# A change to a kernel

A Trainium2 kernel in raw Bass. Each change is traced through the code before it is run; then its result is given, and at the end why.

## The inputs

The reference program's inputs, by name, type and shape:

~~~text
L0_attn_x: float32 [1, 4096, 256]
L0_attn_Wq: float32 [256, 256]
L0_attn_bq: float32 [256]
L0_attn_Wk: float32 [256, 256]
L0_attn_bk: float32 [256]
L0_attn_Wv: float32 [256, 256]
L0_attn_bv: float32 [256]
L0_attn_Wo: float32 [256, 256]
L0_attn_bo: float32 [256]
L0_ffn_w1_w: float32 [1024, 256]
L0_ffn_w1_s: float32 [1024]
L0_ffn_w2_w: float32 [1024, 256]
L0_ffn_w2_s: float32 [1024]
L0_ffn_h1_w: float32 [1024, 1024]
L0_ffn_h1_s: float32 [1024]
L0_ffn_h2_w: float32 [1024, 1024]
L0_ffn_h2_s: float32 [1024]
L0_ffn_w3_w: float32 [256, 1024]
L0_ffn_w3_s: float32 [256]
~~~

## The kernel

This version passes the check below. Parts that the changes do not touch are left out, as marked.

~~~python
import concourse.bass as bass
from concourse import mybir
from contextlib import ExitStack
import numpy as np
F32 = mybir.dt.float32
F32R = mybir.dt.float32r
BF16 = mybir.dt.bfloat16
ACT = mybir.ActivationFunctionType
ALU = mybir.AluOpType
AX = mybir.AxisListType
P = 128
T = 4096
D = 256
DH = D // P
HEADS = 16
HD = D // HEADS
CH = 512
NCH = T // CH
TPC = CH // P
NT = T // P
QUAD = 4
NQUAD = HEADS // QUAD
F = 1024
FK = F // P
VW = HD + 1
VROW = HEADS * VW + (32 - VW)
PARTS = 3
TERMS = [(0, 0), (0, 1), (1, 0), (1, 1), (0, 2), (2, 0)]
SROWS = HD * len(TERMS)
TURN = -1
TURN_LAG = 4
SLACK = 28 * CH
FIRST_EARLY = 3
FIRST_AHEAD = 4
RING_R = 4
RING_K = 3
RING_P = 4
MASKED = -1e30
EPS = 1e-5
def project(nc, block, keep, io, qp_d, kp_d, v_d, front):
    PAIRS = 2
    NU = PAIRS * NCH
    BUFS = 3
    SLOTS = 3
    with ExitStack() as ctx:
        def sb(name, shape, dt=F32):
            return ctx.enter_context(nc.sbuf_tensor("pr_" + name, shape, dt))
        def sem(name):
            return keep.enter_context(nc.semaphore("pr_" + name))
        w = [sb(f"w{a}", [P, DH, D]) for a in "qkv"]
        bias = sb("bias", [P, 2 * PAIRS])
        xt = sb("xt", [P, BUFS, DH, CH])
        cos = sb("cos", [P, BUFS, CH])
        sin = sb("sin", [P, BUFS, CH])
        lin = sb("lin", [P, 2, 2, CH])
        t1 = sb("t1", [P, 2, 2, CH])
        t2 = sb("t2", [P, 2, CH])
        full = sb("full", [P, 2, 2, CH])
        rest = sb("rest", [P, 2, 2, CH])
        parts = sb("parts", [P, SLOTS, PARTS, 2, CH], BF16)
        vals = sb("vals", [P, 2, 2, HEADS, VW])
        main_ps = [ctx.enter_context(nc.psum_tensor(f"pr_main{i}", [P, CH], F32)) for i in range(4)]
        v_ps = [ctx.enter_context(nc.psum_tensor(f"pr_v{i}", [P, 2, D], F32)) for i in range(2)]
        w_loaded = [sem(f"w{a}_loaded") for a in "qkv"]
        bias_loaded = sem("bias_loaded")
        x_loaded = [sem(f"x_loaded{u}") for u in range(BUFS)]
        cos_loaded = [sem(f"cos_loaded{u}") for u in range(BUFS)]
        sin_loaded = [sem(f"sin_loaded{u}") for u in range(BUFS)]
        v_ones = sem("v_ones")
        main_ready = sem("main_ready")
        lin_ready = sem("lin_ready")
        t1_ready = sem("t1_ready")
        t2_ready = sem("t2_ready")
        full_ready = sem("full_ready")
        hi_ready = sem("hi_ready")
        rest_ready = sem("rest_ready")
        mid_ready = sem("mid_ready")
        parts_ready = sem("parts_ready")
        parts_stored = [sem(f"parts_stored{s}") for s in range(SLOTS)]
        v_ready = sem("v_ready")
        v_taken = sem("v_taken")
        v_stored = [sem(f"v_stored{s}") for s in range(2)]
        def load_weight(queue, i, name):
            queue.dma_start(w[i][:, :, :], io[name].rearrange("(c p) o -> p c o", p=P)).then_inc(w_loaded[i], 16)
        def load(queue, n):
            u = n % BUFS
            queue.dma_start(xt[:, u, :, :], io["xT"][n]).then_inc(x_loaded[u], 16)
            queue.dma_start(cos[:, u, :], io["cos"][n]).then_inc(cos_loaded[u], 16)
            queue.dma_start(sin[:, u, :], io["sin"][n]).then_inc(sin_loaded[u], 16)
        @block.tensor
        def _(pe):
            def main(g):
                n, m = divmod(g, PAIRS)
                if m == 0:
                    pe.wait_ge(x_loaded[n % BUFS], 16 * (n // BUFS + 1))
                if n == 0:
                    pe.wait_ge(w_loaded[m], 16)
                for half in range(2):
                    if g >= 2:
                        pe.wait_ge(lin_ready, 2 * (g - 2) + half + 1)
                        pe.wait_ge(t2_ready, 2 * (g - 2) + half + 1)
                    bank = main_ps[2 * (g % 2) + half]
                    for c in range(DH):
                        last = nc.tensor.matmul(bank[:, :], w[m][:, c, half * P:(half + 1) * P], xt[:, n % BUFS, c, :],
                                                start=(c == 0), stop=(c == DH - 1))
                    last.then_inc(main_ready, 1)
            def values(n, i):
                if n == 0 and i == 0:
                    pe.wait_ge(w_loaded[2], 16)
                if n > 0:
                    pe.wait_ge(v_taken, 2 * (n - 1) + i + 1)
                for j in range(2):
                    tile = slice((2 * i + j) * P, (2 * i + j + 1) * P)
                    for c in range(DH):
                        last = nc.tensor.matmul(v_ps[i][:, j, :], xt[:, n % BUFS, c, tile], w[2][:, c, :],
                                                start=(c == 0), stop=(c == DH - 1))
                last.then_inc(v_ready, 1)
            for g in range(NU):
                main(g)
                values(*divmod(g, PAIRS))
        @block.scalar
        def _(act):
            def linear(g):
                m = g % PAIRS
                for half in range(2):
                    act.wait_ge(main_ready, 2 * g + half + 1)
                    if g >= 2:
                        act.wait_ge(t1_ready, 2 * (g - 2) + half + 1)
                    nc.scalar.activation(lin[:, g % 2, half, :], main_ps[2 * (g % 2) + half][:, :], ACT.Identity,
                                         bias=bias[:, 2 * m + half:2 * m + half + 1]).then_inc(lin_ready, 1)
            def take_values(n, i):
                if n == 0:
                    act.wait_ge(v_ones, 1)
                else:
                    act.wait_ge(v_stored[i], 32 * n)
                act.wait_ge(v_ready, 2 * n + i + 1)
                nc.scalar.activation(vals[:, i, :, :, 0:HD], v_ps[i][:, :, :].rearrange("p j (h d) -> p j h d", d=HD), ACT.Copy
                                     ).then_inc(v_taken, 1)
            load_weight(act, 0, "WqT")
            act.dma_start(bias[:, :], io["bias"]).then_inc(bias_loaded, 16)
            act.dma_start(cos[:, 0, :], io["cos"][0]).then_inc(cos_loaded[0], 16)
            act.dma_start(sin[:, 0, :], io["sin"][0]).then_inc(sin_loaded[0], 16)
            for n in range(1, BUFS):
                load(act, n)
            act.wait_ge(bias_loaded, 16)
            linear(0)
            for g in range(NU + 1):
                if g + 1 < NU:
                    linear(g + 1)
                if g < NU:
                    take_values(*divmod(g, PAIRS))
                    act.wait_ge(full_ready, 2 * g + 2)
                    if g >= SLOTS:
                        act.wait_ge(parts_stored[g % SLOTS], 16 * 2 * (g // SLOTS))
                    nc.scalar.activation(parts[:, g % SLOTS, 0, :, :], full[:, g % 2, :, :], ACT.Copy).then_inc(hi_ready, 1)
                if g >= 1:
                    act.wait_ge(rest_ready, g)
                    nc.scalar.activation(parts[:, (g - 1) % SLOTS, 1, :, :], rest[:, (g - 1) % 2, :, :], ACT.Copy
                                         ).then_inc(mid_ready, 1)
                n, m = divmod(g, PAIRS)
                if m == 1 and 1 <= n and n - 1 + BUFS < NCH:
                    act.wait_ge(v_ready, 2 * n)
                    act.wait_ge(t1_ready, 2 * PAIRS * n)
                    act.wait_ge(t2_ready, 2 * PAIRS * n)
                    load(act, n - 1 + BUFS)
        @block.gpsimd
        def _(pool):
            nc.gpsimd.memset(vals[:, :, :, :, :], 1.0).then_inc(v_ones, 1)
            nc.gpsimd.memset(front.vq[:, NT * QUAD * VW:], 0.0).then_inc(front.pad_ready, 1)
            for g in range(NU):
                n, m = divmod(g, PAIRS)
                if m == 0:
                    pool.wait_ge(cos_loaded[n % BUFS], 16 * (n // BUFS + 1))
                for half in range(2):
                    pool.wait_ge(lin_ready, 2 * g + half + 1)
                    if g >= 2:
                        pool.wait_ge(full_ready, 2 * (g - 2) + half + 1)
                    nc.gpsimd.tensor_tensor(t1[:, g % 2, half, :], lin[:, g % 2, half, :], cos[:, n % BUFS, :], ALU.mult
                                            ).then_inc(t1_ready, 1)
        @block.vector
        def _(dve):
            dve.wait_ge(bias_loaded, 16)
            for g in range(NU + 2):
                n, m = divmod(g, PAIRS)
                if g < NU:
                    if m == 0:
                        dve.wait_ge(sin_loaded[n % BUFS], 16 * (n // BUFS + 1))
                    for half in range(2):
                        dve.wait_ge(lin_ready, 2 * g + half + 1)
                        if g >= 1:
                            dve.wait_ge(full_ready, 2 * (g - 1) + 2 - half)
                        nc.vector.scalar_tensor_tensor(out=t2[:, half, :], in0=main_ps[2 * (g % 2) + half][:, :],
                                                       scalar=bias[:, 2 * m + half:2 * m + half + 1], in1=sin[:, n % BUFS, :],
                                                       op0=ALU.add, op1=ALU.mult).then_inc(t2_ready, 1)
                if 1 <= g <= NU:
                    dve.wait_ge(hi_ready, g)
                    if g >= 3:
                        dve.wait_ge(parts_ready, g - 2)
                    nc.vector.tensor_tensor(rest[:, (g - 1) % 2, :, :], full[:, (g - 1) % 2, :, :], parts[:, (g - 1) % SLOTS, 0, :, :],
                                            ALU.subtract).then_inc(rest_ready, 1)
                if g < NU:
                    dve.wait_ge(t2_ready, 2 * g + 2)
                    for half, op in enumerate((ALU.subtract, ALU.add)):
                        dve.wait_ge(t1_ready, 2 * g + half + 1)
                        nc.vector.tensor_tensor(full[:, g % 2, half, :], t1[:, g % 2, half, :], t2[:, 1 - half, :], op
                                                ).then_inc(full_ready, 1)
                if 2 <= g:
                    dve.wait_ge(mid_ready, g - 1)
                    nc.vector.tensor_tensor(parts[:, (g - 2) % SLOTS, 2, :, :], rest[:, (g - 2) % 2, :, :],
                                            parts[:, (g - 2) % SLOTS, 1, :, :], ALU.subtract).then_inc(parts_ready, 1)
        @block.sync
        def _(sp):
            sp.dma_start(xt[:, 0, :, :], io["xT"][0]).then_inc(x_loaded[0], 16)
            load_weight(sp, 2, "WvT")
            load_weight(sp, 1, "WkT")
            for dst, src in ((front.ident32, "ident"), (front.mask32, "mask"), (front.causal, "causal")):
                sp.dma_start(dst[:, :], io[src]).then_inc(front.consts_loaded, 16)
            sp.dma_start(front.kst[SROWS:SROWS + PARTS, :, :].rearrange("p h t -> p (h t)").bitcast(F32), io["ones"]).then_inc(front.ones_loaded, 16)
            for g in range(NU):
                n, m = divmod(g, PAIRS)
                early = n - 2
                if 0 <= early < FIRST_EARLY:
                    if m == 0:
                        for slot in range(SLOTS):
                            sp.wait_ge(parts_stored[slot], 16 * 2 * len(range(slot, PAIRS * (early + 1), SLOTS)))
                    front.load_first(sp, qp_d, kp_d, early, range(m, len(TERMS), PAIRS))
                sp.wait_ge(parts_ready, g + 1)
                for half in range(2):
                    sp.dma_start((qp_d, kp_d)[m].rearrange("a (p f) n t -> f p a n t", f=2)[half, :, :, n, :],
                                 parts[:, g % SLOTS, :, half, :]).then_inc(parts_stored[g % SLOTS], 16)
                sp.wait_ge(v_taken, g + 1)
                for j in range(2):
                    sp.dma_start(v_d[:, :, n, 2 * m + j, :].rearrange("q p e -> p q e"),
                                 vals[:, m, j, :, :].rearrange("p (q h) e -> p q (h e)", q=NQUAD)
                                 ).then_inc(v_stored[m], 16)
            for s in range(SLOTS):
                sp.wait_ge(parts_stored[s], 16 * 2 * len(range(s, NU, SLOTS)))
            for i in range(2):
                sp.wait_ge(v_stored[i], 32 * NCH)
    return dict(lin_ready=(lin_ready, 2 * NU), t2_ready=(t2_ready, 2 * NU), v_taken=(v_taken, 2 * NCH),
                v_stored0=(v_stored[0], 32 * NCH), v_stored1=(v_stored[1], 32 * NCH))
def attend_plan():
    blocks = []
    for quad in range(NQUAD):
        blocks += [(quad, c) for c in (range(NCH) if quad % 2 == 0 else reversed(range(NCH)))]
    units = [(n, i, h, s) for n, (_, c) in enumerate(blocks) for i in range(TPC) for h in range(QUAD) for s in range(c + 1)]
    groups = [(n, j) for n, (_, c) in enumerate(blocks) for j in range(TPC * (c + 1))]
    last_unit = {x[0]: k for k, x in enumerate(units)}
    turn_after = {min(k + TURN_LAG, len(units) - 1): n for n, k in last_unit.items()}
    rows = []
    for k, x in enumerate(units):
        rows.append(x)
        if k in turn_after:
            rows.append((turn_after[k], TURN, 0, 0))
    return blocks, rows, groups
def row_width(c, i, s):
    return CH if s < c else (i + 1) * P
def key_start(c, j):
    return max(0, j * P - c * CH)
def rows_before_keys(blocks, rows, groups):
    turn_at = {n: r for r, (n, i, _, _) in enumerate(rows) if i == TURN}
    size = [QUAD * TPC * (c * CH + (TPC + 1) * P // 2) for _, c in blocks]
    total = sum(size)
    before, r, row_cols, key_cols, start = [], 0, 0, 0, 0
    for n, j in groups:
        c = blocks[n][1]
        for h in range(QUAD):
            if (j, h) == (0, 0):
                start = key_cols
            rise = size[n + 1] if n + 1 < NQUAD * NCH else 0
            lead = size[n] + (key_cols - start) * (rise - size[n]) // size[n]
            if blocks[n][0] not in (0, NQUAD - 1):
                lead = max(size)
            goal = min(total, key_cols + lead + SLACK)
            while r < len(rows) and (row_cols < goal or rows[r][1] == TURN):
                m, i, _, s = rows[r]
                row_cols += 0 if i == TURN else row_width(blocks[m][1], i, s)
                r += 1
            assert r > turn_at[n]
            before.append(r)
            key_cols += CH - key_start(c, j)
    assert r == len(rows)
    return before
def attend(nc, block, keep, io, qp_d, kp_d, v_d, max_d, o_d, front, prep, projected):
    blocks, rows, groups = attend_plan()
    before = rows_before_keys(blocks, rows, groups)
    NB = len(blocks)
    NG = len(groups)
    last_row = {n: r for r, (n, i, _, _) in enumerate(rows) if i != TURN}
    turn_at = {n: r for r, (n, i, _, _) in enumerate(rows) if i == TURN}
    last_group = {n: g for g, (n, _) in enumerate(groups)}
    out_after = {min(g + 1, NG - 1): n for n, g in last_group.items()}
    diagonal_at = [r for r, (n, i, _, s) in enumerate(rows) if i != TURN and s == blocks[n][1]]
    diagonal = {r: k for k, r in enumerate(diagonal_at)}
    MR = PARTS * QUAD * TPC
    PREP_QUAD = NQUAD - 1
    prep_block = blocks.index((PREP_QUAD, NCH - 1))
    rows_done = min(g for g in range(NG) if before[QUAD * g + QUAD - 1] == len(rows))
    with ExitStack() as ctx:
        def sb(name, shape, dt=F32):
            return ctx.enter_context(nc.sbuf_tensor("at_" + name, shape, dt))
        def sem(name):
            return keep.enter_context(nc.semaphore("at_" + name))
        qst = [front.qst, sb("q_stack1", [P, NCH, QUAD, CH], BF16)]
        kst = [front.kst, sb("k_stack1", [P, QUAD, T], BF16)]
        vq = [front.vq, sb("values1", [P, NT * QUAD * VW + 32 - VW])]
        probs = sb("probs", [P, RING_P, QUAD, CH])
        outs = sb("outs", [P, 2, CH])
        ident32, mask32, masked = front.ident32, front.mask32, front.masked
        ident = sb("ident", [P, P], BF16)
        mask = sb("mask", [P, P], BF16)
        causal = front.causal
        segmax = sb("segmax", [P, 2, QUAD * TPC, NCH])
        negmax = sb("negmax", [P, QUAD * TPC])
        maxrest = sb("maxrest", [P, QUAD * TPC])
        maxparts = sb("maxparts", [P, 2, PARTS, QUAD * TPC], BF16)
        maxrows = sb("maxrows", [MR, 2, P], BF16)
        row_ps = [ctx.enter_context(nc.psum_tensor(f"at_row{i}", [P, CH], F32)) for i in range(RING_R)]
        key_ps = [ctx.enter_context(nc.psum_tensor(f"at_key{i}", [P, CH], F32)) for i in range(RING_K)]
        o_ps = ctx.enter_context(nc.psum_tensor("at_o", [P, CH], F32))
        consts_ready = sem("consts_ready")
        pad_ready = sem("pad_ready")
        ones_loaded = [front.ones_loaded, sem("ones_loaded1")]
        first_loaded = front.first_loaded
        stacks_loaded = [sem(f"stacks_loaded{q}") for q in range(NQUAD)]
        values_loaded = [sem(f"values_loaded{q}") for q in range(NQUAD)]
        rows_ready = sem("rows_ready")
        rows_taken = sem("rows_taken")
        split = sem("split")
        maxparts_ready = sem("maxparts_ready")
        max_spilled = sem("max_spilled")
        max_stored = [sem(f"max_stored{i}") for i in range(4)]
        keys_ready = sem("keys_ready")
        probs_ready = sem("probs_ready")
        probs_used = sem("probs_used")
        out_taken = sem("out_taken")
        out_stored = [sem(f"out_stored{i}") for i in range(2)]
        @block.gpsimd
        def _(pool):
            def load(u, quad):
                q_v = qp_d.rearrange("a (q h d) n t -> a q d h n t", q=NQUAD, d=HD)
                k_v = kp_d.rearrange("a (q h d) n t -> a q d h (n t)", q=NQUAD, d=HD)
                start = 6 if quad == 1 else last_group[(quad - 1) * NCH - 1] + 1
                for r, (qa, ka) in enumerate(TERMS):
                    part = slice(r * HD, (r + 1) * HD)
                    for h in range(QUAD):
                        pool.wait_ge(probs_used, start + 7 * (QUAD * r + h) // 2)
                        pool.dma_start(qst[u][part, :, h, :], q_v[qa, quad, :, h]).then_inc(stacks_loaded[quad], 16)
                        pool.dma_start(kst[u][part, h, :], k_v[ka, quad, :, h]).then_inc(stacks_loaded[quad], 16)
            def load_values(u, quad):
                pool.dma_start(vq[u][:, 0:NT * QUAD * VW], v_d[quad].rearrange("p n i e -> p (n i e)")
                               ).then_inc(values_loaded[quad], 16)
            for i in range(2):
                pool.wait_ge(*projected[f"v_stored{i}"])
            load_values(0, 0)
            nc.gpsimd.memset(vq[1][:, NT * QUAD * VW:], 0.0).then_inc(pad_ready, 1)
            for quad in range(1, NQUAD):
                load(quad % 2, quad)
                load_values(quad % 2, quad)
            pool.wait_ge(probs_used, last_group[PREP_QUAD * NCH - 1] + 1)
            prep.fill(pool)
            prep.inverse_root(pool, 0)
        @block.sync
        def _(sp):
            def store_max(n):
                u, c = blocks[n][0] % 2, blocks[n][1]
                sp.wait_ge(rows_taken, turn_at[n] + 1)
                sp.dma_start(max_d[n].rearrange("a (r x) -> (a r) x", x=P), maxrows[:, n % 2, :]).then_inc(max_spilled, 16)
                sp.wait_ge(max_spilled, 16 * (n + 1))
                if n >= 4:
                    sp.wait_ge(max_stored[n % 4], 16 * (n // 4))
                sp.dma_start(qst[u][SROWS:SROWS + PARTS, c, :, :].rearrange("a h t -> a (h t)"), max_d[n]
                             ).then_inc(max_stored[n % 4], 16)
            def store_out(n):
                quad, c = blocks[n]
                sp.wait_ge(out_taken, n + 1)
                for h in range(QUAD):
                    sp.dma_start(o_d[c, :, quad * QUAD + h, :], outs[32 * h:32 * h + VW, n % 2, :]).then_inc(out_stored[n % 2], 16)
            sp.dma_start(kst[1][SROWS:SROWS + PARTS, :, :].rearrange("p h t -> p (h t)").bitcast(F32), io["ones"]).then_inc(ones_loaded[1], 16)
            for c in range(FIRST_EARLY, FIRST_AHEAD):
                front.load_first(sp, qp_d, kp_d, c)
            done = 0
            for g in range(NG):
                for h in range(QUAD):
                    for r in range(done, before[QUAD * g + h]):
                        n, i, _, _ = rows[r]
                        if i == TURN:
                            store_max(n)
                            if n + FIRST_AHEAD < NCH:
                                front.load_first(sp, qp_d, kp_d, n + FIRST_AHEAD)
                    done = before[QUAD * g + h]
                if g in out_after:
                    n = out_after[g]
                    store_out(n)
                    if n == prep_block:
                        prep.load_consts(sp)
                    if n == prep_block + 1:
                        sp.wait_ge(out_stored[prep_block % 2], 16 * QUAD * (prep_block // 2 + 1))
                        prep.load(sp, 0)
                if g == rows_done:
                    prep.spread(sp, 0)
            prep.store_x1(sp, 0)
        @block.tensor
        def _(pe):
            def row_unit(r):
                n, i, h, s = rows[r]
                if r >= RING_R:
                    pe.wait_ge(rows_taken, r - RING_R + 1)
                bank = row_ps[r % RING_R]
                if i == TURN:
                    if n == 0:
                        pe.wait_ge(consts_ready, 2)
                    pe.wait_ge(maxparts_ready, n + 1)
                    nc.tensor.matmul(bank[0:MR, 0:P], maxparts[:, n % 2, :, :].rearrange("p a r -> p (a r)"), ident[:, :],
                                     start=True, stop=True).then_inc(rows_ready, 1)
                    return
                quad, c = blocks[n]
                u = quad % 2
                w = row_width(c, i, s)
                last = nc.tensor.matmul(bank[:, 0:w], qst[u][0:SROWS, c, h, i * P:(i + 1) * P],
                                        kst[u][0:SROWS, h, s * CH:s * CH + w], start=True, stop=True)
                last.then_inc(rows_ready, 1)
            def key_unit(g, h):
                n, j = groups[g]
                quad, c = blocks[n]
                u = quad % 2
                m = QUAD * g + h
                q0 = key_start(c, j)
                if m >= RING_K:
                    pe.wait_ge(probs_ready, m - RING_K + 1)
                bank = key_ps[m % RING_K]
                last = nc.tensor.matmul(bank[:, q0:CH], kst[u][0:SROWS + PARTS, h, j * P:(j + 1) * P],
                                        qst[u][0:SROWS + PARTS, c, h, q0:CH], start=True, stop=(j < TPC * c))
                if j >= TPC * c:
                    last = nc.tensor.matmul(bank[:, q0:q0 + P], ident[:, :], mask[:, :], start=False, stop=True)
                last.then_inc(keys_ready, 1)
            def values(g):
                n, j = groups[g]
                quad, c = blocks[n]
                u = quad % 2
                q0 = key_start(c, j)
                if j == 0 and n > 0:
                    pe.wait_ge(out_taken, n)
                if j == 0 and n % NCH == 0:
                    pe.wait_ge(values_loaded[quad], 16)
                    if quad == 1:
                        pe.wait_ge(pad_ready, 1)
                pe.wait_ge(probs_ready, QUAD * (g + 1))
                for h in range(QUAD):
                    at = j * QUAD * VW + h * VW
                    last = nc.tensor.matmul(o_ps[32 * h:32 * h + 32, q0:CH], vq[u][:, at:at + 32],
                                            probs[:, g % RING_P, h, q0:CH], start=(j == 0), stop=(g == last_group[n]))
                last.then_inc(probs_used, 1)
            pe.wait_ge(*projected["lin_ready"])
            pe.wait_ge(*projected["t2_ready"])
            pe.wait_ge(front.pad_ready, 1)
            done = 0
            for g, (n, j) in enumerate(groups):
                for h in range(QUAD):
                    for r in range(done, before[QUAD * g + h]):
                        m, i, head, s = rows[r]
                        if (i, head, s) == (0, 0, 0):
                            quad, c = blocks[m]
                            if quad == 0:
                                pe.wait_ge(first_loaded[c], 12 * 16)
                            elif m % NCH == 0:
                                pe.wait_ge(stacks_loaded[quad], 2 * QUAD * len(TERMS) * 16)
                        row_unit(r)
                    done = before[QUAD * g + h]
                    if (n, j, h) == (0, 0, 0):
                        pe.wait_ge(*projected["v_taken"])
                    if j == 0 and h == 0:
                        if n % NCH == 0 and n < 2 * NCH:
                            pe.wait_ge(ones_loaded[n // NCH], 16)
                        pe.wait_ge(max_stored[n % 4], 16 * (n // 4 + 1))
                    key_unit(g, h)
                if g > 0:
                    values(g - 1)
                i = g - rows_done - 4
                if i == 0:
                    pe.wait_ge(rows_taken, len(rows))
                if 0 <= i < TPC:
                    prep.project(pe, 0, i, row_ps[i // 2])
                if i == 12:
                    prep.turn(pe, 0, row_ps)
            values(NG - 1)
        @block.vector
        def _(dve):
            def segment(r):
                n, i, h, s = rows[r]
                w = row_width(blocks[n][1], i, s)
                dve.wait_ge(rows_ready, r + 1)
                if s == blocks[n][1]:
                    if diagonal[r] >= 2:
                        dve.wait_ge(rows_taken, diagonal_at[diagonal[r] - 2] + 1)
                    nc.vector.tensor_tensor_reduce(out=masked[:, diagonal[r] % 2, 0:w], in0=row_ps[r % RING_R][:, 0:w], in1=causal[:, CH - w:CH],
                                                   scale=1.0, scalar=MASKED, op0=ALU.add, op1=ALU.max,
                                                   accum_out=segmax[:, n % 2, h * TPC + i, s:s + 1]).then_inc(rows_taken, 1)
                    return
                nc.vector.tensor_reduce(segmax[:, n % 2, h * TPC + i, s:s + 1], row_ps[r % RING_R][:, 0:w],
                                        op=ALU.max, axis=AX.X).then_inc(rows_taken, 1)
            def finish(n):
                c = blocks[n][1]
                dve.wait_ge(rows_taken, last_row[n] + 1)
                nc.vector.tensor_reduce(negmax[:, :], segmax[:, n % 2, :, 0:c + 1], op=ALU.max, axis=AX.X, negate=True
                                        ).then_inc(split, 1)
                dve.wait_ge(split, 4 * n + 1)
                nc.vector.tensor_copy(maxparts[:, n % 2, 0, :], negmax[:, :]).then_inc(split, 1)
                dve.wait_ge(split, 4 * n + 2)
                nc.vector.tensor_tensor(maxrest[:, :], negmax[:, :], maxparts[:, n % 2, 0, :], ALU.subtract).then_inc(split, 1)
                dve.wait_ge(split, 4 * n + 3)
                nc.vector.tensor_copy(maxparts[:, n % 2, 1, :], maxrest[:, :]).then_inc(split, 1)
                dve.wait_ge(split, 4 * n + 4)
                nc.vector.tensor_tensor(maxparts[:, n % 2, 2, :], maxrest[:, :], maxparts[:, n % 2, 1, :], ALU.subtract
                                        ).then_inc(maxparts_ready, 1)
            def take_turn(r):
                n = rows[r][0]
                dve.wait_ge(rows_ready, r + 1)
                if n >= 2:
                    dve.wait_ge(max_spilled, 16 * (n - 1))
                nc.vector.tensor_copy(maxrows[:, n % 2, :], row_ps[r % RING_R][0:MR, 0:P]).then_inc(rows_taken, 1)
            dve.wait_ge(front.consts_loaded, 48)
            nc.vector.tensor_copy(ident[:, :], ident32[:, :]).then_inc(consts_ready, 1)
            nc.vector.tensor_copy(mask[:, :], mask32[:, :]).then_inc(consts_ready, 1)
            for r, (n, i, _, _) in enumerate(rows):
                if i == TURN:
                    take_turn(r)
                else:
                    segment(r)
                    if r == last_row[n]:
                        finish(n)
                        if n == NB - 2:
                            prep.invert_den(dve, 0)
            dve.wait_ge(prep.consts_loaded, prep.CONSTS)
            prep.scale(dve, 0)
            dve.wait_ge(prep.filled, 1)
            prep.norm(dve, 0, row_ps)
            for i, (high, low) in enumerate((front.w1, front.w2)):
                dve.wait_ge(prep.w_loaded[i], 16)
                split_weight(dve, high[:, :, :], low[:, :, :], front.w_raw[i][:, :, :], prep.w_split, 2 * i)
                if i == 0:
                    prep.split_x1t(dve, 0, row_ps)
        @block.scalar
        def _(act):
            def take_out(n):
                act.wait_ge(probs_used, last_group[n] + 1)
                if n >= 2:
                    act.wait_ge(out_stored[n % 2], 16 * QUAD * (n // 2))
                nc.scalar.activation(outs[:, n % 2, :], o_ps[:, :], ACT.Copy).then_inc(out_taken, 1)
            for g, (n, j) in enumerate(groups):
                q0 = key_start(blocks[n][1], j)
                if g >= RING_P:
                    act.wait_ge(probs_used, g - RING_P + 1)
                for h in range(QUAD):
                    m = QUAD * g + h
                    act.wait_ge(keys_ready, m + 1)
                    nc.scalar.activation(probs[:, g % RING_P, h, q0:CH], key_ps[m % RING_K][:, q0:CH], ACT.Exp, scale=HD ** -0.5
                                         ).then_inc(probs_ready, 1)
                if g in out_after:
                    take_out(out_after[g])
    return dict(probs_used=(probs_used, NG), probs_ready=(probs_ready, QUAD * NG), out_taken=(out_taken, NB),
                out_stored0=(out_stored[0], 16 * QUAD * (NB // 2)), out_stored1=(out_stored[1], 16 * QUAD * (NB // 2)))
class Front:
    def __init__(self, nc, ctx):
        W = DH * F
        STACK = NCH * QUAD * CH // 2
        VALUES = (NT * QUAD * VW + 32 - VW + 7) // 8 * 8
        X1T = 2 * DH * CH
        SMALL = 2 * P + 4 * FK + D + 64
        base = -(-nc.sbuf_base // 32) * 32
        ctx.enter_context(nc.sbuf_tensor("fr_words", [P, 2 * STACK + VALUES + 2 * X1T + SMALL], F32))
        def place(name, at, shape, dt=F32):
            return nc.alloc_sbuf_tensor_at("fr_" + name, shape, dt, offset=base + 4 * at)
        def sem(name):
            return ctx.enter_context(nc.semaphore("fr_" + name))
        self.qst = place("q_stack", 0, [P, NCH, QUAD, CH], BF16)
        self.kst = place("k_stack", STACK, [P, QUAD, T], BF16)
        self.vq = place("values", 2 * STACK, [P, NT * QUAD * VW + 32 - VW])
        self.w1 = [place(f"w1_{a}", k * W, [P, DH, F], F32R) for k, a in enumerate("hl")]
        self.w2 = [place(f"w2_{a}", (2 + k) * W, [P, DH, F], F32R) for k, a in enumerate("hl")]
# ... lines 581 to 609 left out
        self.consts_loaded = sem("consts_loaded")
        self.pad_ready = sem("pad_ready")
        self.ones_loaded = sem("ones_loaded")
        self.first_loaded = [sem(f"first_loaded{c}") for c in range(NCH)]
# ... lines 614 to 618 left out
    def h2_part(self, b, c):
        return self.h2[:, 4 * b:4 * b + 4, c * P:(c + 1) * P]
    def split_h2(self, nc, dve, m, c, source):
        src = source[c // 4][:, c % 4, :].rearrange("p (a t) -> p a t", t=P)
        nc.vector.tensor_copy(self.h2_part(0, c), src).then_inc(self.h2_high, 1)
        dve.wait_ge(self.h2_high, m * FK + (c + 1))
        nc.vector.tensor_tensor(self.h2_part(1, c), src, self.h2_part(0, c).bitcast(F32), ALU.subtract).then_inc(self.h2_ready, 1)
    def load_first(self, queue, qp_d, kp_d, c, terms=range(len(TERMS))):
        q_v = qp_d.rearrange("a (q h d) n t -> a q d n h t", q=NQUAD, d=HD)
        k_v = kp_d.rearrange("a (q h d) n t -> a q d n h t", q=NQUAD, d=HD)
        for r in terms:
            qa, ka = TERMS[r]
            part = slice(r * HD, (r + 1) * HD)
            queue.dma_start(self.qst[part, c, :, :], q_v[qa, 0, :, c]).then_inc(self.first_loaded[c], 16)
            queue.dma_start(self.kst[part, :, c * CH:(c + 1) * CH], k_v[ka, 0, :, c]).then_inc(self.first_loaded[c], 16)
def split_weight(dve, high, low, raw, split, done):
    dve.tensor_copy(high, raw).then_inc(split, 1)
    dve.wait_ge(split, done + 1)
    dve.tensor_tensor(low, raw, high.bitcast(F32), ALU.subtract).then_inc(split, 1)
class Prepare:
    def __init__(self, nc, ctx, io, front, o_d, x1_d, den_d):
        def sem(name):
            return ctx.enter_context(nc.semaphore("pp_" + name))
        self.nc, self.io, self.front = nc, io, front
        self.o_d, self.x1_d, self.den_d = o_d, x1_d, den_d
        self.den = ctx.enter_context(nc.sbuf_tensor("pp_den", [P, 2, HEADS * CH // P], F32))
# ... lines 645 to 666 left out
    def fill(self, pool):
        front = self.front
        self.nc.gpsimd.memset(front.power[:, :], -0.5).then_inc(self.filled, 1)
        pool.wait_ge(self.filled, 1)
    def load_consts(self, queue):
# ... lines 672 to 678 left out
    CONSTS = 16 * 6
    COPIES = P // HEADS
    def load(self, queue, n):
        u, c = n % 2, NCH - 1 - n
        queue.dma_start(self.den[:, u, :], self.o_d[c, HD].rearrange("h (a b) -> (h a) b", b=HEADS * CH // P)
                        ).then_inc(self.den_loaded[u], 16)
        queue.dma_start(self.front.o[:, u, :, :], self.o_d[c, 0:HD].rearrange("(a e) h t -> (e h) a t", a=DH)
                        ).then_inc(self.o_loaded[u], 16)
        queue.dma_start(self.front.x[:, u, :, :], self.io["x"].rearrange("(n i p) d -> n p i d", i=TPC, p=P)[c]
                        ).then_inc(self.x_loaded[u], 16)
# ... lines 689 to 697 left out
    def store_x1(self, queue, n):
        queue.wait_ge(self.x1_ready, TPC * (n + 1))
        queue.dma_start(self.x1_d[n], self.front.x1[:, :, :]).then_inc(self.x1_stored, 16)
    def inverse_root(self, pool, n):
        pool.wait_ge(self.var_ready, n + 1)
        self.nc.gpsimd.tensor_tensor(self.front.rstd[:, :], self.front.var[:, :], self.front.power[:, :], ALU.pow
                                     ).then_inc(self.rstd_ready, 1)
    def project(self, pe, n, i, bank):
# ... lines 706 to 719 left out
    def invert_den(self, dve, n):
        dve.wait_ge(self.den_loaded[n % 2], 16 * (n // 2 + 1))
        self.nc.vector.reciprocal(self.den[:, n % 2, :], self.den[:, n % 2, :]).then_inc(self.den_ready, 1)
# ... lines 723 to 733 left out
    NORM = 4
# ... lines 735 to 771 left out
def widen(nc, block, keep, io, h2_d, front, prep, attended):
    with ExitStack() as ctx:
        def sb(name, shape, dt=F32):
            return ctx.enter_context(nc.sbuf_tensor("wi_" + name, shape, dt))
        def sem(name):
            return keep.enter_context(nc.semaphore("wi_" + name))
# ... lines 778 to 786 left out
        fb = [ctx.enter_context(nc.psum_tensor(f"wi_f{i}", [P, CH], F32)) for i in range(4)]
        pb = [ctx.enter_context(nc.psum_tensor(f"wi_p{i}", [P, CH], F32)) for i in range(2)]
# ... lines 789 to 797 left out
        h2_stored = [sem(f"h2_stored{s}") for s in range(2)]
        @block.gpsimd
        def _(pool):
            for n in range(1, NCH):
                prep.inverse_root(pool, n)
        @block.sync
        def _(sp):
            sp.wait_ge(*attended["probs_used"])
            for i in range(2):
                sp.wait_ge(*attended[f"out_stored{i}"])
            for k in range(FK):
                sp.dma_start(h1w_raw[:, :, k * P:(k + 1) * P],
                             io["h1T"].rearrange("(c p) f -> p c f", p=P)[:, :, k * P:(k + 1) * P]).then_inc(h1w_loaded[k], 16)
                if k == 1:
                    prep.load(sp, 1)
            for n in range(NCH):
                if n + 1 < NCH:
                    prep.spread(sp, n + 1)
                if n + 2 < NCH:
                    prep.load(sp, n + 2)
                if n == NCH - 1:
                    sp.wait_ge(prep.turned, DH * NCH)
                    sp.wait_ge(prep.x1_stored, 16 * NCH)
                    for c in range(FK):
                        sp.dma_start(front.h2w_raw[:, c, :], io["h2T"][c * P:(c + 1) * P, :]).then_inc(front.h2w_loaded, 16)
                    for s in range(2):
                        sp.wait_ge(h2_stored[s], 16 * FK // 2)
                    for b in range(2):
                        sp.dma_start(front.h2f[b][:, :, :], h2_d[0][:, b * FK // 2:(b + 1) * FK // 2, :]).then_inc(front.h2_loaded, 16)
                for k in range(FK):
                    if k == FK - 1 and n + 1 < NCH:
                        prep.store_x1(sp, n + 1)
                    sp.wait_ge(hid_taken, n * FK + k + 1)
                    sp.dma_start(h2_d[n, :, k, :], h2[:, k % 2, :]).then_inc(h2_stored[k % 2], 16)
            for s in range(2):
                sp.wait_ge(h2_stored[s], 16 * NCH * FK // 2)
            sp.wait_ge(prep.x1_stored, 16 * NCH)
        @block.tensor
        def _(pe):
            def product(bank, w, moving, count, cols, made=None, before=0):
                m = 0
                for c in range(count):
                    if made is not None:
                        pe.wait_ge(made, before + c + 1)
                    for a, b in ((0, 0), (0, 1), (1, 0)):
                        last = nc.tensor.matmul(bank[:, :], w[a][:, c, cols], moving(b, c),
                                                start=(m == 0), stop=(m == 3 * count - 1))
                        m += 1
                return last
            pe.wait_ge(prep.w_split, 4)
            for name in ("probs_ready", "out_taken"):
                pe.wait_ge(*attended[name])
            for n in range(NCH):
                x1t = front.x1t[n % 2]
                pe.wait_ge(prep.x1t_ready, DH * (n + 1))
                for k in range(FK):
                    cols = slice(k * P, (k + 1) * P)
                    if k >= 2:
                        pe.wait_ge(pair_taken, n * FK + k - 1)
                    elif n > 0:
                        pe.wait_ge(hid_taken, (n - 1) * FK + 6 + 2 * k)
                    product(fb[2 * (k % 2)], front.w1, lambda b, c: x1t[:, b, c, :], DH, cols)
                    product(fb[2 * (k % 2) + 1], front.w2, lambda b, c: x1t[:, b, c, :], DH, cols).then_inc(pair_ready, 1)
                for k in range(FK):
                    if n + 1 < NCH and k == 4:
                        pe.wait_ge(prep.x1t_ready, DH * (n + 1))
                        for i in range(TPC):
                            prep.project(pe, n + 1, i, pb[i // 2])
                    if n + 1 < NCH and k == 7:
                        prep.turn(pe, n + 1, pb)
                    if n == 0:
                        pe.wait_ge(h1w_split, 2 * (k + 1))
                    if k < 4:
                        pe.wait_ge(pair_taken, n * FK + 7 + k // 2)
                    else:
                        pe.wait_ge(hid_taken, n * FK + k - 3)
                    product(fb[k % 4], h1w, lambda b, c: h1[b][:, c, :], FK, slice(k * P, (k + 1) * P),
                            h1_ready if k == 0 else None, FK * n).then_inc(hid_ready, 1)
        @block.scalar
        def _(act):
            act.wait_ge(prep.consts_loaded, prep.CONSTS)
            for n in range(NCH):
                for k in range(FK):
                    act.wait_ge(pair_ready, n * FK + (k + 1))
                    nc.scalar.activation(silu[:, k % 2, :], fb[2 * (k % 2)][:, :], ACT.Silu, scale=front.s1[:, k:k + 1]
                                         ).then_inc(silu_ready, 1)
                for k in range(FK):
                    act.wait_ge(hid_ready, n * FK + (k + 1))
                    if n * FK + k >= 2:
                        act.wait_ge(h2_stored[k % 2], 16 * (n * FK // 2 + k // 2))
                    nc.scalar.activation(h2[:, k % 2, :], fb[k % 4][:, :], ACT.Gelu, scale=front.hs[:, k:k + 1]
                                         ).then_inc(hid_taken, 1)
        @block.vector
        def _(dve):
            def split_h1w(k):
                cols = slice(k * P, (k + 1) * P)
                dve.wait_ge(h1w_loaded[k], 16)
                split_weight(dve, h1w[0][:, :, cols], h1w[1][:, :, cols], h1w_raw[:, :, cols], h1w_split, 2 * k)
            for n in range(NCH):
                for k in range(FK):
                    if n + 1 < NCH and k == 4:
                        prep.invert_den(dve, n + 1)
                    dve.wait_ge(silu_ready, n * FK + (k + 1))
                    nc.vector.scalar_tensor_tensor(out=gated[:, k % 2, :], in0=fb[2 * (k % 2) + 1][:, :],
                                                   scalar=front.s2[:, k:k + 1], in1=silu[:, k % 2, :],
                                                   op0=ALU.mult, op1=ALU.mult).then_inc(pair_taken, 1)
                    dve.wait_ge(pair_taken, n * FK + (k + 1))
                    nc.vector.tensor_copy(h1[0][:, k, :], gated[:, k % 2, :]).then_inc(h1_high, 1)
                    dve.wait_ge(h1_high, n * FK + (k + 1))
                    nc.vector.tensor_tensor(h1[1][:, k, :], gated[:, k % 2, :], h1[0][:, k, :].bitcast(F32), ALU.subtract
                                            ).then_inc(h1_ready, 1)
                    if n == 0 and k in (3, 5):
                        split_h1w((k - 3) // 2)
                if n == 0:
                    for k in range(2, FK):
                        split_h1w(k)
                if n + 1 < NCH:
                    prep.scale(dve, n + 1)
                    prep.norm(dve, n + 1, pb)
                    prep.split_x1t(dve, n + 1, pb)
                else:
                    dve.wait_ge(pair_ready, NCH * FK)
                    dve.wait_ge(front.h2w_loaded, FK * 16)
                    for c in range(FK):
                        split_weight(dve, front.h2w_high[:, c, :], front.h2w_low[:, c, :], front.h2w_raw[:, c, :],
                                     front.h2w_split, 2 * c)
                    dve.wait_ge(front.h2_loaded, 32)
                    for c in range(FK):
                        dve.wait_ge(hid_ready, n * FK + c + 1)
                        front.split_h2(nc, dve, 0, c, front.h2f)
    return dict(hid_ready=(hid_ready, NCH * FK), hid_taken=(hid_taken, NCH * FK))
def narrow(nc, block, keep, io, x1_d, h2_d, out, front, widened):
    with ExitStack() as ctx:
        def sb(name, shape, dt=F32):
            return ctx.enter_context(nc.sbuf_tensor("na_" + name, shape, dt))
        def sem(name):
            return keep.enter_context(nc.semaphore("na_" + name))
# ... lines 935 to 951 left out
        hb = [ctx.enter_context(nc.psum_tensor(f"na_h{i}", [P, CH], F32)) for i in range(4)]
        yb = [ctx.enter_context(nc.psum_tensor(f"na_y{i}", [P, CH], F32)) for i in range(2)]
# ... lines 954 to 972 left out
        NORM = 3
# ... lines 974 to 979 left out
        def h2_count(m, u):
            return (m + (2 - u)) * 16
        @block.gpsimd
        def _(pool):
            nc.gpsimd.memset(power[:, :], -0.5).then_inc(power_ready, 1)
            pool.wait_ge(power_ready, 1)
            with pool.Fori(0, NCH - 1) as n:
                pool.wait_ge(var_ready, n + 1)
                nc.gpsimd.tensor_tensor(rstd[:, :], var[:, :], power[:, :], ALU.pow).then_inc(rstd_ready, 1)
            for p in range(2):
                pair = slice(2 * p, 2 * p + 2)
                pool.wait_ge(var_ready, NCH + p)
                nc.gpsimd.tensor_tensor(rstd[:, pair], var[:, pair], power[:, pair], ALU.pow).then_inc(rstd_ready, 1)
        @block.sync
        def _(sp):
            sp.dma_start(hs[:, :], io["hs2"]).then_inc(consts_loaded, 16)
            sp.dma_start(s3[:, :], io["s3"].partition_broadcast(P)).then_inc(consts_loaded, 16)
            def load_h2(n, u):
                for b in range(2):
                    sp.dma_start(h2f[u][b][:, :, :], h2_d[n][:, b * FK // 2:(b + 1) * FK // 2, :]).then_inc(h2_loaded[u], 16)
            sp.wait_ge(front.h2_loaded, 32)
            sp.sem_inc(h2_loaded[0], 32)
            load_h2(1, 1)
            sp.dma_start(x1[:, :, :], x1_d[0]).then_inc(x1_loaded, 16)
            sp.sem_inc(out_stored, 16)
            for n in range(NCH):
                if n + 2 < NCH:
                    sp.wait_ge(h2_ready, n * FK + FK)
                    load_h2(n + 2, n % 2)
                if n + 1 < NCH:
                    sp.wait_ge(y_scaled, n + 1)
                    sp.dma_start(x1[:, :, :], x1_d[n + 1]).then_inc(x1_loaded, 16)
                rows = out.rearrange("(n i p) d -> n p i d", i=TPC, p=P)[NCH - 1 - n]
                if n + 1 < NCH:
                    sp.wait_ge(out_ready, n * TPC + TPC)
                    sp.dma_start(rows, y[:, :, :]).then_inc(out_stored, 16)
                else:
                    for p in range(2):
                        pair = slice(2 * p, 2 * p + 2)
                        sp.wait_ge(out_ready, n * TPC + 2 * p + 2)
                        sp.dma_start(rows[:, pair, :], y[:, pair, :]).then_inc(out_stored, 16)
            sp.wait_ge(out_stored, 16 * (NCH + 2))
        @block.tensor
        def _(pe):
            pe.wait_ge(*widened["hid_taken"])
            pe.wait_ge(front.h2w_split, 2 * FK)
            pe.sem_inc(y_ready, 2)
            pe.sem_inc(hid_ready, FK)
            def body(n, u, prepare, fetch):
                for k in range(FK):
                    pe.wait_ge(hid_taken, n * FK + (k + 1))
                    cols = slice(k * P, (k + 1) * P)
                    m = 0
                    for c in range(FK):
                        if k == 0:
                            pe.wait_ge(h2_ready, n * FK + (c + 1))
                        for a, b in ((0, 0), (0, 1), (1, 0)):
                            last = nc.tensor.matmul(hb[k % 4][:, :], h2w[a][:, c, cols], front.h2_part(b, c),
                                                    start=(m == 0), stop=(m == 3 * FK - 1))
                            m += 1
                    last.then_inc(hid_ready, 1)
                pe.wait_ge(weight_split, 2)
                for i in range(TPC):
                    tile = slice(i * P, (i + 1) * P)
                    m = 0
                    for c in range(FK):
                        if i == 0:
                            pe.wait_ge(h3_ready, n * FK + (c + 1 + 2))
                        for a, b in ((0, 0), (0, 1), (1, 0)):
                            last = nc.tensor.matmul(yb[i // 2][:, (i % 2) * D:(i % 2 + 1) * D], h3[b][:, c, tile],
                                                    w3[a][:, c, :], start=(m == 0), stop=(m == 3 * FK - 1))
                            m += 1
                    if i % 2:
                        last.then_inc(y_ready, 1)
            chunks(pe, body)
        @block.scalar
        def _(act):
            act.dma_start(w3_raw[:, :, :], io["w3T"].rearrange("(c p) o -> p c o", p=P)).then_inc(w3_loaded, 16)
            act.sem_inc(hid_taken, 4)
            act.wait_ge(consts_loaded, 32)
            def body(n, u, prepare, fetch):
                for k in range(FK):
                    act.wait_ge(hid_ready, n * FK + (k + 1 + FK))
                    act.wait_ge(h3_ready, n * FK + (k + 1))
                    nc.scalar.activation(h3f[:, k % 2, :], hb[k % 4][:, :], ACT.Gelu, scale=hs[:, k:k + 1]
                                         ).then_inc(hid_taken, 1)
            chunks(act, body)
# ... lines 1067 to 1141 left out
_SHAPES = {
# ... lines 1143 to 1149 left out
def build(nc, io, out):
    qp_d = nc.dram_tensor("q_parts", [PARTS, D, NCH, CH], BF16, kind="Internal").ap()
    kp_d = nc.dram_tensor("k_parts", [PARTS, D, NCH, CH], BF16, kind="Internal").ap()
    v_d = nc.dram_tensor("values", [NQUAD, P, NCH, TPC, QUAD * VW], F32, kind="Internal").ap()
    max_d = nc.dram_tensor("maxima", [NQUAD * NCH, PARTS, QUAD * CH], BF16, kind="Internal").ap()
    o_d = nc.dram_tensor("outputs", [NCH, VW, HEADS, CH], F32, kind="Internal").ap()
    x1_d = nc.dram_tensor("x1", [NCH, P, TPC, D], F32, kind="Internal").ap()
    h2_d = nc.dram_tensor("hidden2", [NCH, P, FK, CH], F32, kind="Internal").ap()
    den_d = nc.dram_tensor("denominators", [NCH, HEADS, CH], F32, kind="Internal").ap()
    with ExitStack() as ctx:
        front = Front(nc, ctx)
        prep = Prepare(nc, ctx, io, front, o_d, x1_d, den_d)
        block = ctx.enter_context(nc.Block())
        projected = project(nc, block, ctx, io, qp_d, kp_d, v_d, front)
        attended = attend(nc, block, ctx, io, qp_d, kp_d, v_d, max_d, o_d, front, prep, projected)
        widened = widen(nc, block, ctx, io, h2_d, front, prep, attended)
        narrow(nc, block, ctx, io, x1_d, h2_d, out, front, widened)
def shape_constants():
    theta = np.float32(2500.0) ** (np.float32(-2.0) * np.arange(HD // 2, dtype=np.float32) / np.float32(HD))
    angle = np.arange(1, T + 1, dtype=np.float32)[None, :] * np.tile(theta, P // (HD // 2))[:, None]
# ... lines 1170 to 1180 left out
def kernel(**inputs):
# ... lines 1182 to 1185 left out
    def columns(v):
        return v.reshape(-1, P).T
    def halves(v):
        return v.reshape(HEADS, 2, HD // 2, -1).transpose(1, 0, 2, 3).reshape(D, -1)
# ... lines 1190 to 1202 left out
    io = {k: nc.dram_tensor("in_" + k, s, F32, kind="ExternalInput").ap() for k, s in _SHAPES.items()}
    out = nc.dram_tensor("out", [T, D], F32, kind="ExternalOutput").ap()
# ... lines 1205 to 1208 left out
~~~

## The check

Each version is built for the chip and then run in the instruction-level simulator with its race detector on. The run must end, and the outputs must be finite and agree with the reference within bounds. A version can fail by a data race, a semaphore race, a deadlock, NaN or inf, wrong values, a read of memory that it has not written, or a refusal by the build. The simulator fills memory that was never written with NaN and refuses most reads of bytes that still belong to an earlier tile.

## Change 1, to the kernel above

~~~diff
--- before.py
+++ after.py
@@ -210,29 +210,33 @@
                                             parts[:, (g - 2) % SLOTS, 1, :, :], ALU.subtract).then_inc(parts_ready, 1)
         @block.sync
         def _(sp):
+            def store_parts(g):
+                sp.wait_ge(parts_ready, g + 1)
+                for half in range(2):
+                    sp.dma_start((qp_d, kp_d)[g % PAIRS].rearrange("a (p f) n t -> f p a n t", f=2)[half, :, :, g // PAIRS, :],
+                                 parts[:, g % SLOTS, :, half, :]).then_inc(parts_stored[g % SLOTS], 16)
             sp.dma_start(xt[:, 0, :, :], io["xT"][0]).then_inc(x_loaded[0], 16)
             load_weight(sp, 2, "WvT")
             load_weight(sp, 1, "WkT")
             for dst, src in ((front.ident32, "ident"), (front.mask32, "mask"), (front.causal, "causal")):
                 sp.dma_start(dst[:, :], io[src]).then_inc(front.consts_loaded, 16)
             sp.dma_start(front.kst[SROWS:SROWS + PARTS, :, :].rearrange("p h t -> p (h t)").bitcast(F32), io["ones"]).then_inc(front.ones_loaded, 16)
-            for g in range(NU):
+            for g in range(NU + 2):
                 n, m = divmod(g, PAIRS)
-                early = n - 2
+                if g < NU:
+                    sp.wait_ge(v_taken, g + 1)
+                    for j in range(2):
+                        sp.dma_start(v_d[:, :, n, 2 * m + j, :].rearrange("q p e -> p q e"),
+                                     vals[:, m, j, :, :].rearrange("p (q h) e -> p q (h e)", q=NQUAD)
+                                     ).then_inc(v_stored[m], 16)
+                if g >= 2:
+                    store_parts(g - 2)
+                early = n - 3
                 if 0 <= early < FIRST_EARLY:
                     if m == 0:
                         for slot in range(SLOTS):
                             sp.wait_ge(parts_stored[slot], 16 * 2 * len(range(slot, PAIRS * (early + 1), SLOTS)))
                     front.load_first(sp, qp_d, kp_d, early, range(m, len(TERMS), PAIRS))
-                sp.wait_ge(parts_ready, g + 1)
-                for half in range(2):
-                    sp.dma_start((qp_d, kp_d)[m].rearrange("a (p f) n t -> f p a n t", f=2)[half, :, :, n, :],
-                                 parts[:, g % SLOTS, :, half, :]).then_inc(parts_stored[g % SLOTS], 16)
-                sp.wait_ge(v_taken, g + 1)
-                for j in range(2):
-                    sp.dma_start(v_d[:, :, n, 2 * m + j, :].rearrange("q p e -> p q e"),
-                                 vals[:, m, j, :, :].rearrange("p (q h) e -> p q (h e)", q=NQUAD)
-                                 ).then_inc(v_stored[m], 16)
             for s in range(SLOTS):
                 sp.wait_ge(parts_stored[s], 16 * 2 * len(range(s, NU, SLOTS)))
             for i in range(2):
@@ -353,9 +357,10 @@
             for i in range(2):
                 pool.wait_ge(*projected[f"v_stored{i}"])
             load_values(0, 0)
-            nc.gpsimd.memset(vq[1][:, NT * QUAD * VW:], 0.0).then_inc(pad_ready, 1)
             for quad in range(1, NQUAD):
                 load(quad % 2, quad)
+                if quad == 1:
+                    nc.gpsimd.memset(vq[1][:, NT * QUAD * VW:], 0.0).then_inc(pad_ready, 1)
                 load_values(quad % 2, quad)
             pool.wait_ge(probs_used, last_group[PREP_QUAD * NCH - 1] + 1)
             prep.fill(pool)
~~~

### Trace

1. Hunks in order.
 - Project, sync queue: a helper `store_parts(g)` holds the old parts store (`parts_ready`, `parts`, `qp_d`/`kp_d`, `parts_stored[g % SLOTS]`).
 - The loop becomes `range(NU + 2)`, NU = 16. The `vals` to `v_d` store (`v_taken`, `v_stored`) comes first under `g < NU`, then `store_parts(g - 2)`, then `load_first` with `early = n - 3` instead of `n - 2`, now after the stores.
 - Attend, gpsimd: the memset of the `vq[1]` tail (`pad_ready`) moves from before `load(1, 1)` to after it.

2. Coverage of the loop. Values stores run for g = 0..15, two DMAs each, so `v_stored[m]` ends at 8 * 32 = 256 = `32 * NCH`. Parts stores run for g - 2 = 0..15. Units per slot are 6, 5, 5, which is what the closing `16 * 2 * len(range(s, NU, SLOTS))` asks. `early` is 0, 1, 2 at n = 3, 4, 5 (g = 6..11), with m = 0 giving terms 0, 2, 4 and m = 1 giving 1, 3, 5. Each `first_loaded[c]` gets 12 DMAs, 192, matching `12 * 16`. At g = 16, 17 n is 8 and early 5, so nothing extra is loaded. Indexing in the helper uses `g % PAIRS` and `g // PAIRS`, equal to the old m and n of that unit.

3. Can the two-unit lag deadlock against three slots? ACT at unit G waits `parts_stored[G % SLOTS] >= 32 * (G // 3)`, so it needs the store of unit G - 3, issued by SP in iteration G - 1.
 - First trip, G = 3: SP iteration 2 needs `v_taken >= 3`, incremented by ACT's `take_values(1, 0)` in its iteration 2, already passed. It then needs `parts_ready >= 1`, made by DVE iteration 2 after `hi_ready >= 2` and `mid_ready >= 1`, both from ACT iteration 1.
 - Middle, G = 9: SP iteration 8 needs `v_taken >= 9` (ACT iteration 8) and `parts_ready >= 7` (DVE iteration 8, which needs `mid_ready >= 7` from ACT iteration 7, `hi_ready >= 8` from ACT iteration 7, and `lin_ready` of unit 8, from `linear(8)` in ACT iteration 7).
 - Last, G = 15: SP iteration 14, `v_taken >= 15`, `parts_ready >= 13`; the same pattern.
 Nothing SP waits for sits behind the ACT wait.

4. Can `take_values` stall SP? At unit G it waits `v_stored[i] >= 32 * n`, the stores of unit G - 2, in SP iteration G - 2. Before that SP has needed only `v_taken` up to G - 1, `parts_ready` up to G - 4 and the early waits of step 5. For G = 8 SP iteration 6 stores values of unit 6 after iteration 5 ended with `parts_ready >= 4`, made by DVE iteration 5. That is reachable before ACT unit 8. PE's `v_taken` waits lag by two units as before. No cycle.

5. Do the early loads see finished stores? At g = 6, early = 0: units 0 and 1 are needed, and the waits are 32, 32, 0. SP has issued units 0..4 by then. Slot 0 holds units 0 and 3, so could unit 3's increments stand in for unit 0's? The Trainium skill's DMA page warns that two DMAs in flight on one semaphore can fill each other's count. Here unit 3's store follows `parts_ready >= 4`, which follows ACT's write of slot 0 for unit 3, itself behind `parts_stored[0] >= 32`. Unit 0's two stores have fully landed before unit 3's are issued.
 At g = 8 the target is units 0..3, counts 64, 32, 32; issued are 0..6. Slot 0 reaches 64 before unit 6 is issued by the same chain; slot 1's unit 1 and slot 2's unit 2 likewise precede units 4 and 5.
 At g = 10, units 0..5 need 64 each, issued to unit 8: unit 8 shares slot 2 with unit 5, gated by ACT's wait of 64. Every wait is met by one definite set of increments. The m = 1 half follows on the same sequencer, so its loads are also issued after the waits.

6. Overwrites in project. `parts` slot reuse is closed by ACT's `parts_stored` wait; DVE's part 2 comes behind `mid_ready` of that unit. `vals` reuse is closed by `v_stored[i]`. The ones column is read by the first values DMA now without any parts wait first: ACT waited `v_ones` before `v_taken`, so SP's `v_taken >= 1` carries the memset.

7. What did the old order imply that is now gone? Formerly the last values store followed `parts_ready >= 16`, so `v_stored` full told Pool that DVE had finished. Now the last values store of unit 15 may be issued with only `parts_ready >= 13` seen (iteration 14). Pool's first attend actions after the `v_stored` waits must be rechecked.
 `load_values(0, 0)` reads `v_d`, covered by `v_stored`, and writes `front.vq[:, 0:2176]`, outside the scoped project tensors and disjoint from the zeroed pad.

8. Where does the memset land? Offsets from the common scoped start: `q_stack1` 0..32768, `k_stack1` to 65536, `values1` from 65536, tail at 65536 + 2176 * 4 = 74240..74300. In project: weights 6144, bias about 32, `xt` 12288, `cos` and `sin` 6144 each, `lin` and `t1` 8192 each, `t2` 4096, `full` and `rest` 8192 each, so `parts` spans about 67616..86048. The tail lies in `parts` slot 1, used by unit 13. At the old position, in the new order, this write could meet unit 13's still unfinished store. The memset is moved, so the wait now in front of it decides.

9. Does `load(1, 1)` give that order? Its first wait is `probs_used >= 6`, its last 6 + 7 * 23 // 2 = 86. `probs_used` follows `key_unit`, which follows `max_stored[0] >= 16`. That DMA is issued by SP's `store_max(0)`, after project's closing waits for all `parts_stored` and `v_stored`. So the memset and also the loads into `q_stack1` and `k_stack1` are behind every `parts` read, and, through `parts_ready`, behind DVE, Pool and ACT use of `full`, `rest`, `lin` and `t1`. PE's reads of `xt` precede its own later increments.

10. Is the later pad still in time? PE waits `pad_ready` at quad 1's first values step, group 144. Pool needs only `probs_used >= 86` to finish `load(1, 1)`, below 144, so no deadlock. `load_values` writes columns 0..2175, disjoint from the pad.

11. Other attend writes over project memory. `probs` starts near 74304, over `parts` and `vals`; ACT's first Exp waits `keys_ready`, behind the same `max_stored` chain. `outs`, `ident`, `mask`, `segmax`, the max tensors and `maxrows` start at 107072 or above, past project's end near 90400, so DVE's early copies touch no moved access. The ones DMA into `kst[1]` is issued by SP after the closing waits.

12. PSUM: row banks replace `main_ps`, guarded by `projected["lin_ready"]` and `["t2_ready"]`; the first key banks replace `v_ps`, guarded by `v_taken`. Row units may start when `first_loaded[0]` reaches 192, but those guards come earlier in PE's program and do not depend on SP order.

13. Weighing. No fault was found. The riskiest access is the pad memset over old `parts` bytes, closed by `pool.wait_ge(probs_used, start + 7 * (QUAD * r + h) // 2)` inside `load`, through `max_stored` and SP's final `parts_stored` waits. The early loads are closed by ACT's slot waits. The omitted lines are untouched by this change. The forecast is a pass.

Verdict before the run: it passes the check (chance of passing: 93 in 100).

### Result

The version passed the check. It also gave the right result on a Trainium2 chip.

## Why change 1 passed

A near version failed with a data race:

~~~text
RaceCondition: Single-core race (core 0)
WRITE(at_values1) without proper synchronization with prior op READ(pr_parts) that updates pr_parts_stored1 to 144, but this WRITE only waited on pr_parts_stored1 >= 128. The prior op is SDMA packets on HWDGE queue of SP (qSPDynamicHW) engines 0,1,2,3,4,5,6,7,8,9,10,11,12,13,14,15 (#101 on engine 0).
Prior Instruction I-1065 :  SP DMACopy wait:S[pr_parts_ready]>=14 out=[dt.bfloat16@k_parts_set+3072:[[8192, 128], [1048576, 3], [1, 512]]] in=[dt.bfloat16@pr_parts_set+3072:[[9216, 128], [1024, 3], [1, 512]]] queue=qSPDynamicHW mode=Copy oob_is_err=True cce_op=AluOpType.bypass single_packet=False ant_dge_precooked=True  update:S[pr_parts_stored1]+=16
[cut]
~~~

From that version to this one:

~~~diff
--- before.py
+++ after.py
@@ -358,7 +358,8 @@
                 pool.wait_ge(*projected[f"v_stored{i}"])
             load_values(0, 0)
-            nc.gpsimd.memset(vq[1][:, NT * QUAD * VW:], 0.0).then_inc(pad_ready, 1)
             for quad in range(1, NQUAD):
                 load(quad % 2, quad)
+                if quad == 1:
+                    nc.gpsimd.memset(vq[1][:, NT * QUAD * VW:], 0.0).then_inc(pad_ready, 1)
                 load_values(quad % 2, quad)
             pool.wait_ge(probs_used, last_group[PREP_QUAD * NCH - 1] + 1)
~~~

The fragile place is the `vq[1]` tail. It sits at bytes 74240..74300 of the scoped space. Project's `parts` occupies 67616..86048, and slot 1 of it, 73760..79904, holds unit 13 last.

In the new sync loop, iteration 15 issues the last `v_d` stores before `store_parts(13)`. Full `v_stored` therefore no longer implies that unit 13 has been read out. In the near version Pool ran the memset right after those waits. The message shows it: `WRITE(at_values1)` against `READ(pr_parts)`, a store behind `pr_parts_ready` >= 14, which is unit 13. It takes `pr_parts_stored1` to 144, while the write had seen only 128, four units of 32.

Here the memset follows `load(1, 1)`, whose first wait is `pool.wait_ge(probs_used, start + 7 * (QUAD * r + h) // 2)` with value 6. `probs_used` follows key units, those follow `max_stored`, and that follows `store_max`. SP issues `store_max` only after project's closing `parts_stored` waits, which ask 160 for slot 1.

The deciding rule comes from the message and the code: a compute write over reused bytes that a sync-queue DMA reads needs a wait that covers the last read. The full count of that read's semaphore does so. The Trainium skill's DMA page agrees that only the full increment means completion, and adds that when a later descriptor of the same queue and engine completes, an earlier one has finished reading. In the kernel before the change, the last values store stood behind `parts_ready >= 16` and after every parts store had been issued.

The trace in hindsight. The forecast was right. Steps 7 to 9 decided it. Step 7 saw that the last values store now has only `parts_ready >= 13` behind it. Step 8 placed the tail in slot 1, unit 13, the very pair in the near message. Step 9 closed it through `probs_used` and `max_stored`. Recounted: offsets 67616, 74240, 74300 and 107072; waits 6 and 86; first quad 1 group 144; slot counts of 6, 5 and 5 units. The pass settles the deadlock doubts of steps 3, 4 and 10. The chip run gave the right result. No step rested on left-out lines.

To carry over. When stores on one queue are reordered, check each later phase that reuses their source buffer: a wait on one store's semaphore may have covered the other store only by issue order. Place the reusing write behind a wait that implies the last read's full count.
